# A change to a kernel

A Trainium2 kernel in Tile. Each change is traced through the code before it is run; then its result is given, and at the end why.

## The reference

~~~python
import numpy as np
import jax
import jax.numpy as jnp
def _softmax(x, axis=-1):
    return jax.nn.softmax(x, axis=axis)
def _gelu(x):
    return jax.nn.gelu(x, approximate=True)
def _silu(x):
    return jax.nn.silu(x)
def _sigmoid(x):
    return jax.nn.sigmoid(x)
def _layernorm(x, axis=-1, eps=1e-05):
    m = jnp.mean(x, axis=axis, keepdims=True)
    v = jnp.var(x, axis=axis, keepdims=True)
    return (x - m) / jnp.sqrt(v + eps)
def _scatter_add(tgt, idx, src, axis=0):
    return tgt.at[idx].add(src)
def _segment_sum(src, seg, n):
    return jax.ops.segment_sum(src, seg, n)
kernel_name = 'mk_gnn_preln_d1_gnn_r16_d8cdef'
def setup_inputs(seed: int=0):
    np.random.seed(seed)
    _w = jnp.asarray
    def _rec_inputs():
        import jax
        import jax.numpy as jnp
        _gk = jax.random.key(seed)
        x = -0.0002117 + 1 * jax.random.normal(jax.random.fold_in(_gk, 1), (625, 512), jnp.float32)
        _s = jax.random.randint(jax.random.fold_in(_gk, 2), (10000,), 0, 625, jnp.int32)
        _d = jax.random.randint(jax.random.fold_in(_gk, 3), (10000,), 0, 625, jnp.int32)
        _loop = jnp.arange(625, dtype=jnp.int32)
        src = jnp.concatenate([_s, _d, _loop])
        dst = jnp.concatenate([_d, _s, _loop])
        _o = jnp.argsort(dst, stable=True)
        src = src[_o]
        dst = dst[_o]
        edge_type_4 = jax.random.randint(jax.random.fold_in(_gk, 12), (20625,), 0, 4, jnp.int32)
        edge_weight = jax.random.uniform(jax.random.fold_in(_gk, 13), (20625,), jnp.float32, 0.0, 0.999995)
        return (x, src, dst, edge_type_4, edge_weight)
    x, src, dst, edge_type_4, edge_weight = _rec_inputs()
    def _L0_gnn_setup():
        import jax, jax.numpy as jnp
        import numpy as np
        DIM = 512
        NUM_REL = 4
        N_NODES = 3125
        N_EDGES = 10000
        def _layer_norm(x, g, b, eps=1e-05):
            mu = jnp.mean(x, axis=-1, keepdims=True)
            var = jnp.mean((x - mu) ** 2, axis=-1, keepdims=True)
            return (x - mu) * jax.lax.rsqrt(var + eps) * g + b
        key = jax.random.key(seed)
        ks = jax.random.split(key, 16)
        s = 1.0 / np.sqrt(DIM)
        inp = {'x': jax.random.normal(ks[0], (N_NODES, DIM), jnp.float32), 'edge_index': jax.random.randint(ks[1], (2, N_EDGES), 0, N_NODES, jnp.int32), 'edge_type': jax.random.randint(ks[2], (N_EDGES,), 0, NUM_REL, jnp.int32), 'edge_weight': jax.random.uniform(ks[3], (N_EDGES,), jnp.float32), 'W_self': jax.random.uniform(ks[4], (DIM, DIM), jnp.float32, -s, s), 'b_self': jnp.zeros((DIM,), jnp.float32), 'W_rel': jax.random.uniform(ks[5], (NUM_REL, DIM, DIM), jnp.float32, -s, s), 'b_rel': jnp.zeros((NUM_REL, DIM), jnp.float32), 'ln1_g': jnp.ones((DIM,), jnp.float32), 'ln1_b': jnp.zeros((DIM,), jnp.float32), 'ln2_g': jnp.ones((DIM,), jnp.float32), 'ln2_b': jnp.zeros((DIM,), jnp.float32), 'W_ffn1': jax.random.uniform(ks[6], (DIM, 2 * DIM), jnp.float32, -s, s), 'b_ffn1': jnp.zeros((2 * DIM,), jnp.float32), 'W_ffn2': jax.random.uniform(ks[7], (2 * DIM, DIM), jnp.float32, -1.0 / np.sqrt(2 * DIM), 1.0 / np.sqrt(2 * DIM)), 'b_ffn2': jnp.zeros((DIM,), jnp.float32)}
        return inp
    _L0_gnn_all = _L0_gnn_setup()
    _L0_gnn_in = {k: v for k, v in _L0_gnn_all.items() if k in ('W_self', 'b_self', 'W_rel', 'b_rel', 'ln1_g', 'ln1_b', 'ln2_g', 'ln2_b', 'W_ffn1', 'b_ffn1', 'W_ffn2', 'b_ffn2')}
    del _L0_gnn_all
    return {'x': x, 'src': src, 'dst': dst, 'edge_type_4': edge_type_4, 'edge_weight': edge_weight, 'L0_gnn_W_self': _L0_gnn_in['W_self'], 'L0_gnn_b_self': _L0_gnn_in['b_self'], 'L0_gnn_W_rel': _L0_gnn_in['W_rel'], 'L0_gnn_b_rel': _L0_gnn_in['b_rel'], 'L0_gnn_ln1_g': _L0_gnn_in['ln1_g'], 'L0_gnn_ln1_b': _L0_gnn_in['ln1_b'], 'L0_gnn_ln2_g': _L0_gnn_in['ln2_g'], 'L0_gnn_ln2_b': _L0_gnn_in['ln2_b'], 'L0_gnn_W_ffn1': _L0_gnn_in['W_ffn1'], 'L0_gnn_b_ffn1': _L0_gnn_in['b_ffn1'], 'L0_gnn_W_ffn2': _L0_gnn_in['W_ffn2'], 'L0_gnn_b_ffn2': _L0_gnn_in['b_ffn2']}
def reference(x, src, dst, edge_type_4, edge_weight, L0_gnn_W_self, L0_gnn_b_self, L0_gnn_W_rel, L0_gnn_b_rel, L0_gnn_ln1_g, L0_gnn_ln1_b, L0_gnn_ln2_g, L0_gnn_ln2_b, L0_gnn_W_ffn1, L0_gnn_b_ffn1, L0_gnn_W_ffn2, L0_gnn_b_ffn2):
    import jax
    import jax.numpy as jnp
    def _L0_gnn_ref(x, edge_index, edge_type, edge_weight, W_self, b_self, W_rel, b_rel, ln1_g, ln1_b, ln2_g, ln2_b, W_ffn1, b_ffn1, W_ffn2, b_ffn2):
        import jax, jax.numpy as jnp
        import numpy as np
        DIM = 512
        NUM_REL = 4
        N_NODES = 3125
        N_EDGES = 10000
        def _layer_norm(x, g, b, eps=1e-05):
            mu = jnp.mean(x, axis=-1, keepdims=True)
            var = jnp.mean((x - mu) ** 2, axis=-1, keepdims=True)
            return (x - mu) * jax.lax.rsqrt(var + eps) * g + b
        n = x.shape[0]
        src, dst = (edge_index[0], edge_index[1])
        xs = x[src]
        total_msg = jnp.zeros_like(xs)
        for r in range(NUM_REL):
            w_r = jnp.where(edge_type == r, edge_weight, 0.0)
            total_msg = total_msg + (xs @ W_rel[r] + b_rel[r]) * w_r[:, None]
        agg = jax.ops.segment_sum(total_msg, dst, num_segments=n)
        deg = jax.ops.segment_sum(edge_weight, dst, num_segments=n)
        agg = agg / jnp.maximum(deg, 1.0)[:, None]
        h = x @ W_self + b_self + agg
        x1 = _layer_norm(x + h, ln1_g, ln1_b)
        ffn = jax.nn.gelu(x1 @ W_ffn1 + b_ffn1, approximate=False) @ W_ffn2 + b_ffn2
        out = _layer_norm(x1 + ffn, ln2_g, ln2_b)
        return out
    edge_index = jnp.stack([src, dst])
    h = jnp.maximum(_layernorm(x, axis=-1), 0.0)
    x = x + _L0_gnn_ref(h, edge_index, edge_type_4, edge_weight, L0_gnn_W_self, L0_gnn_b_self, L0_gnn_W_rel, L0_gnn_b_rel, L0_gnn_ln1_g, L0_gnn_ln1_b, L0_gnn_ln2_g, L0_gnn_ln2_b, L0_gnn_W_ffn1, L0_gnn_b_ffn1, L0_gnn_W_ffn2, L0_gnn_b_ffn2)
    return x
_drawn_inputs = setup_inputs
def setup_inputs(seed=0):
    import zlib
    import numpy as np
    out = dict(_drawn_inputs(seed))
    spreads = {'L0_gnn_b_self': (0.0, 0.1),
     'L0_gnn_b_rel': (0.0, 0.1),
     'L0_gnn_ln1_g': (1.0, 0.2),
     'L0_gnn_ln1_b': (0.0, 0.1),
     'L0_gnn_ln2_g': (1.0, 0.2),
     'L0_gnn_ln2_b': (0.0, 0.1),
     'L0_gnn_b_ffn1': (0.0, 0.417),
     'L0_gnn_b_ffn2': (0.0, 0.1)}
    factors = {}
    for name, (base, spread) in spreads.items():
        noise = np.random.default_rng([zlib.crc32(name.encode()), seed]).standard_normal(out[name].shape)
        drawn = base * np.exp(spread * noise) if base else spread * noise
        out[name] = jnp.asarray(drawn.astype(out[name].dtype))
    for name, factor in factors.items():
        out[name] = (out[name] * factor).astype(out[name].dtype)
    return out
~~~

## The kernel

This version passes the check below. Parts that the changes do not touch are left out, as marked.

~~~python
from contextlib import ExitStack
import math
import concourse.bass as bass
import concourse.tile as tile
from concourse import mybir
from concourse.masks import make_identity
from concourse._compat import with_exitstack
F32 = mybir.dt.float32
F32R = mybir.dt.float32r
I32 = mybir.dt.int32
BF16 = mybir.dt.bfloat16
AF = mybir.ActivationFunctionType
ALU = mybir.AluOpType
P = 128
EG = 3
# ... lines 16 to 22 stand in the diff
        def edge_of(node, sign):
            q = min(node, n_nodes) / n_nodes
            return node * per_node + sign * (4.0 * math.sqrt(n_free * q * (1.0 - q)) + 1.0)
        self.window = []
        for j in range(n_tiles):
            lo = max((n for n in range(n_nodes) if edge_of(n, 1) <= j * P), default=0)
# ... lines 29 to 34 left out
        inner = [j for j in range(n_tiles) if set(self.blocks_of(j)) <= set(range(1, nb - 1))]
# ... lines 36 to 50 left out
    def lines(self):
        outer = [(b, [j for j, bs in enumerate(self.blocks) if bs == [b]]) for b in (0, len(self.first) - 1)]
        return [(b, t[0], min(len(t), most)) for (b, t), most in zip(outer, LINES)]
class Plan:
    class Op:
        pass
    BEHIND = 1.0
# ... lines 58 to 60 left out
    def op(self, engine, us, fn, after=(), take=(), give=(), lag=0.08, rank=None, order=False, level=None):
        o = Plan.Op()
        o.engine, o.us, o.fn, o.take, o.give, o.lag, o.rank, o.level = engine, us, fn, list(take), list(give), lag, rank, level
        if engine == "PE":
            o.lag = max(lag, Plan.BEHIND)
            o.us = us * Plan.LONGER
        o.after = [(a, a.us if order and a.engine == engine else a.us + (0.0 if a.engine == engine == "PE" else a.lag))
                   for a in after if a is not None]
        o.n, o.at, o.nexts, o.buffers = len(self.ops), None, [], {}
# ... lines 70 to 82 left out
    def times(self):
# ... lines 84 to 88 left out
        while left:
# ... lines 90 to 102 left out
            for o in can.values():
# ... lines 104 to 106 left out
                for k in o.take:
                    buffers[k] -= 1
                    if k in unused:
                        o.buffers.setdefault(k, []).append(unused[k].pop(0))
                for k in o.give:
                    k, of, at = (k, None, 0) if isinstance(k, str) else (*k, 0)[:3]
                    back.append((t + o.us + o.lag, k, of.buffers[k][at] if of else None))
# ... lines 114 to 123 left out
def gnn_layer(ctx, tc, x, edges, edge_line, edge_groups, w_self, w_rel, w_ffn1, w_ffn2, rows_in, bf1_in, out, n_edges):
    nc = tc.nc
    N, D = out.shape
    R = w_rel.shape[0]
    F = w_ffn1.shape[2]
    NT = edges.shape[2]
    NB = -(-N // P)
    NP = NB * P
    KD = D // P
# ... lines 133 to 136 left out
    NC = R * NB
    HOTS = 4
    OUTER = (0, NB - 1)
# ... lines 140 to 144 left out
    const = ctx.enter_context(tc.tile_pool(name="const", bufs=1))
# ... lines 146 to 150 left out
    ps_add = ctx.enter_context(tc.tile_pool(name="ps_add", bufs=1, space=bass.MemoryType.PSUM))
    mid = ctx.enter_context(tc.tile_pool(name="mid", bufs=1))
    own_buffers = {"ps": [ps.tile([P, D], F32, name=f"ps_{i}") for i in range(4)],
                   "add": [ps_add.tile([P, D], F32, name=f"add_{i}") for i in range(2)]}
# ... lines 155 to 163 left out
    early = early_stack.enter_context(tc.tile_pool(name="early", bufs=1))
    xs = const.tile([P, NB, D], F32, name="xs")
# ... lines 166 to 168 left out
    ws_sb = const.tile([P, KD, D], F32, name="ws_sb")
# ... lines 170 to 190 left out
        at = sum(n * P + 2 * NEAR + 1 for _, _, n in lines[:i])
# ... lines 192 to 227 left out
    bself_bc, g1_bc, b1_bc, g2_bc, b2_bc, bf2_bc = (
        rows[:, i * D:(i + 1) * D] for i in range(6))
    ident = const.tile([P, P], F32, name="ident")
# ... lines 231 to 235 left out
    INNER = NB - len(OUTER)
    xw = const.tile([P, 5, INNER], F32, name="xw")
    x_cols = const.tile([P, INNER, EG, 3], F32, name="x_cols")
    x_on = const.tile([P, INNER, EG - 1], F32, name="x_on")
# ... lines 240 to 247 left out
    before = early.tile([P, P], F32, name="before")
# ... lines 249 to 259 left out
    def aggregate(st, name, scaled=False):
# ... lines 261 to 263 left out
        if scaled:
            nc.vector.tensor_scalar(t[:, 0:1], mv[:, 1:2], EPS, RS ** -2, op0=ALU.add, op1=ALU.mult)
        else:
            nc.vector.tensor_scalar(t[:, 0:1], mv[:, 1:2], EPS, None, op0=ALU.add)
# ... lines 268 to 273 left out
    def turn(in_, name, n=KD):
        p = buffer("ps").rearrange("p (k q) -> p k q", q=P)
        for k in range(n):
            nc.tensor.transpose(p[:, k, :], in_[:, k * P:(k + 1) * P], ident)
# ... lines 278 to 282 left out
    hT = [const.tile([P, KD, P], F32, tag="T", name=f"hT_{b}", bufs=NB) for b in range(NB)]
    rx = const.tile([P, NB, 3], F32, name="rx")
    def pre_norm(i, mean):
        for c in (slice(0, D // 2), slice(D // 2, D)) if i == 0 else (slice(0, D),):
            nc.vector.tensor_scalar(z[:, i, c], xs[:, i, c], mean, 0.0, op0=ALU.subtract, op1=ALU.max)
        nc.vector.tensor_scalar(rx[:, i, 0:1], var_of[i], EPS, None, op0=ALU.add)
        rsqrt_pow(rx[:, i, :])
    var_of = {}
    def x_stats(i):
        st = work.tile([P, 2 if i == 0 else 1, 6], F32, tag="bn", name=f"st_x{i}", bufs=HOTS)
        w = D // st.shape[1]
        for h in range(st.shape[1]):
            nc.vector.bn_stats(st[:, h, :], xs[:, i, h * w:(h + 1) * w])
# ... lines 296 to 301 left out
    LA = 3
    CH = 2
    NL = NC - KEPT
    held = range(NL - LA * CH, NL)
    kept = {}
    stored = []
    def table_rows(r, i, between=None):
        c = r * NB + i
        cuts = (0, 3 * D // 4, D) if c == NC - 1 else (0, D)
        at = [slice(*h) for h in zip(cuts, cuts[1:])]
        p = [buffer("ps") for h in at]
        for p_, h in zip(p, at):
            for k in range(KD):
                if k == KD // 2 and between:
                    between()
                nc.tensor.matmul(p_[:, :h.stop - h.start], hT[i][:, k, :], wr_sb[r][:, k, h],
                                 start=(k == 0), stop=(k == KD - 1))
        if c >= NL:
            m = kept[c] = const.tile([P, D], F32, name=f"m_{c}")
        else:
# ... lines 322 to 324 left out
            m = kept["pair"][:, k, :]
            if c in held:
                kept[OUTER[0], c] = m
        row0 = r * NP + i * P
        for p_, h in zip(p, at):
            nc.vector.scalar_tensor_tensor(m[:, h], p_[:, :h.stop - h.start], rx[:, i, 1:2],
                                           brel_bc[:, r * D + h.start:r * D + h.stop], op0=ALU.mult, op1=ALU.add)
            stored.append(nc.sync.dma_start(table[row0:row0 + P, h], m[:, h]).ins)
    def self_part(i):
        p = []
        def half_of(k0):
            if k0 == 0:
                p.append(buffer("ps"))
            for k in range(k0, k0 + KD // 2):
# ... lines 339 to 345 stand in the diff
    src_f, dst_f, typ_f = fl[:, 0, :], fl[:, 1, :], fl[:, 2, :]
    wgt = ed[:, 3, :].bitcast(F32)
    row_i = const.tile([P, NT], I32, name="row_i")
    node_i = early.tile([P, 2, NT], I32, name="node_i")
    shift = early.tile([P, 2, NT], F32, name="shift")
    n_out = const.tile([1, 1], I32, name="n_out")
    lim = early.tile([P, 4, NT], F32, name="lim")
    limits = []
    for j in range(NT):
        b0, b1 = plan[j][0], plan[j][-1]
        limits.append(window(b0, j) if b0 == b1 == OUTER[1] else (b0 * P, (b1 + 1) * P))
# ... lines 357 to 362 left out
    def edge_columns():
        nc.vector.scalar_tensor_tensor(row_i, typ_f, float(NP), src_f, op0=ALU.mult, op1=ALU.add)
# ... lines 365 to 380 left out
    NE = sum(n for _, _, n in banked_blocks)
    GW = D // NC
# ... lines 383 to 394 left out
    key_row = node_row[:, :GW * NC]
    w2 = mid.tile([P, 2, NE], F32R, name="w2")
    def outer_columns():
        ki = key[:, 0:2, :].bitcast(I32)
        nc.vector.tensor_copy(fl, ed[:, 0:3, :])
        nc.vector.tensor_scalar(shift, fl[:, 0:2, :], float(ep.gap_at), float(ep.gap), op0=ALU.is_ge, op1=ALU.mult)
# ... lines 401 to 403 left out
        for b, j0, n in banked_blocks:
            to, at = slice(k, k + n), slice(j0, j0 + n)
# ... lines 406 to 414 left out
        for _, j0, n in banked_blocks:
            to, at = slice(k, k + n), slice(j0, j0 + n)
            nc.vector.scalar_tensor_tensor(key[:, 1, to], typ_f[:, at], float(NB), key[:, 1, to],
                                           op0=ALU.mult, op1=ALU.add)
            k += n
        nc.vector.scalar_tensor_tensor(key[:, 1, :], key[:, 2, :], float(NC), key[:, 1, :],
                                       op0=ALU.mult, op1=ALU.add)
    bank = {}
    def empty_bank(k):
        b, n0, n1 = bank_of[k]
        p, t = bank[b, n0], mid.tile([P, D], F32, tag="sum", name=f"sum_{b}_{n0}", bufs=SUM)
# ... lines 426 to 432 left out
        def added():
            if starts_:
                if both > n0:
                    nc.vector.tensor_add(t[:, :(both - n0) * NC].rearrange("p (n c) -> p n c", c=NC),
# ... lines 437 to 450 left out
    OD_W = max(window(b, j)[1] - window(b, j)[0] for k, (b, j) in enumerate(outer_tiles) if not first_of_bank(k))
    def node_hots(k0, n, box):
# ... lines 453 to 455 left out
        for k in range(k0, k0 + n):
# ... lines 457 to 463 left out
            nc.vector.tensor_scalar(ow[:, :(hi - lo) * NC], key_row[:, :(hi - lo) * NC], key[:, 1, k:k + 1],
                                    None, op0=ALU.is_equal)
            box[k] = ow
    def weighted_hots(k0, n, box):
        box["ohw"] = buffer("ohw")
        for k in range(k0, k0 + n):
            for part in range(2):
                nc.scalar.activation(box["ohw"][:, k - k0, part, :], box["oh"][:, k - k0, :], AF.Copy,
                                     scale=w2[:, part, k:k + 1].bitcast(F32))
    def last_of_bank(k):
        return k + 1 == NE or first_of_bank(k + 1)
    def outer_sum(k, k0, box):
# ... lines 476 to 479 left out
        for part in range(2):
            start = part == 0 and first_of_bank(k)
            end = n1 if start else hi
            nc.tensor.matmul(bank[b, n0][:, (lo - n0) * NC:(end - n0) * NC], box["ohw"][:, k - k0, part, :],
                             box[k][:, :(end - lo) * NC], start=start, stop=(last_of_bank(k) and part == 1))
    far = const.tile([P, 2 * len(lines)], F32, name="far")
    spill, place, found, weight, cell, line_f, line_key = [], [], [], [], [], [], []
    for b, _, n in lines:
        spill.append(early.tile([P, n], F32, name=f"spill_{b}"))
        nc.gpsimd.iota(spill[-1], pattern=[[1, n]], base=P * NC * P, channel_multiplier=n,
                       allow_small_or_imprecise_dtypes=True)
        for of, name in ((place, "place"), (found, "found"), (weight, "weight")):
            of.append(early.tile([P, n], F32, name=f"{name}_{b}"))
# ... lines 493 to 497 left out
    def line_columns(i, e):
        b, _, n = lines[i]
        own = slice(NEAR, NEAR + n)
        up = early.tile([P, 2, n + 2 * NEAR + 1], F32, tag="line_up", name=f"line_up{b}", bufs=1)
        nc.vector.tensor_copy(line_f[i], line[i][:, 0:3, :])
        nc.vector.tensor_scalar(up, line_f[i][:, 0:2, :], float(ep.gap_at), float(ep.gap), op0=ALU.is_ge, op1=ALU.mult)
        nc.vector.tensor_add(line_f[i][:, 0:2, :], line_f[i][:, 0:2, :], up)
        s, d, t = (line_f[i][:, f, :] for f in range(3))
        nc.vector.scalar_tensor_tensor(t, t, float(NP), s, op0=ALU.mult, op1=ALU.add)
        nc.vector.scalar_tensor_tensor(line_key[i], t, 1024.0, d, op0=ALU.mult, op1=ALU.add)
        part = early.tile([P, n], F32, tag="line_s", name=f"line_s{b}", bufs=1)
        at = early.tile([P, n], F32, tag="line_t", name=f"line_t{b}", bufs=1)
# ... lines 510 to 513 left out
        e.tensor_scalar(part, s[:, own], 0.5 - P / 2, 1.0 / P, op0=ALU.add, op1=ALU.mult)
        e.tensor_scalar(part, part, near, None, op0=ALU.add)
        e.tensor_scalar(part, part, -near, None, op0=ALU.add)
        e.tensor_scalar(to, s[:, own], float(NC * P - 1), None, op0=ALU.mult)
        e.tensor_add(to, to, d[:, own])
        e.tensor_add(to, to, t[:, own])
        e.tensor_scalar(part, part, float(P - P * NC * P), float(-b * P), op0=ALU.mult, op1=ALU.add)
        e.tensor_sub(part, part, spill[i])
        e.tensor_add(to, to, part)
    def line_check(i):
# ... lines 524 to 526 left out
        for k, at in enumerate((2 * NEAR + 1, NEAR + 1)):
            nc.vector.scalar_tensor_tensor(junk[:, k, :], d[:, NEAR:NEAR + n], 0.0, d[:, at:at + n], op0=ALU.add,
                                           op1=(ALU.is_equal, ALU.is_gt)[k], accum_out=far[:, 2 * i + k:2 * i + k + 1])
    def line_sums(i, k0, k1):
        n, at, key = k1 - k0, slice(k0, k1), line_key[i]
# ... lines 532 to 535 left out
        nc.vector.reduce_sum(earlier, same[:, :, :NEAR], axis=mybir.AxisListType.X)
        nc.vector.scalar_tensor_tensor(earlier, earlier, 0.0, found[i][:, at], op0=ALU.is_equal, op1=ALU.mult)
        nc.vector.tensor_mul(earlier, earlier, place[i][:, at])
        nc.vector.tensor_add(cell[i][:, at], earlier, spill[i][:, at])
        nc.vector.tensor_tensor(same[:, :, NEAR:], same[:, :, NEAR:],
# ... lines 541 to 552 stand in the diff
        scattered[i].append(s.ins)
    def wait_for(i, others, reason):
        for j in others:
            tc.add_manual_dep(i.ins, j.name, mybir.DependencyInfo(mybir.DependencyClass.Sync, mybir.DependencyReason.DATA),
                              reason=reason)
    def after_stores():
        wait_for(nc.gpsimd.memset(idle[:, :2], 0.0), [*stored[:NC - 1], *sum(scattered, [])], "rows are stored")
    def load_sums(i):
        b = lines[i][0]
        sums_w[b] = const.tile([P, NC, P], F32, name=f"sums_w{b}")
        wait_for(nc.scalar.dma_start(sums_w[b], cells[i][:P * NC * P, :].rearrange("(p c n) o -> p c (n o)", p=P, c=NC)),
                 scattered[i][:-1], "all cells are there")
    rdeg = const.tile([P, NB], F32, name="rdeg")
# ... lines 566 to 572 left out
    deg_at = [(slice(0, GROUP0), slice(0, GROUP0)), (slice(GROUP0, GROUP0 + GROUPS), None),
              (slice(GROUP0 + GROUPS, ND), slice(GROUP0 + EG * GROUPS, NT))]
    def degree_columns():
# ... lines 576 to 584 left out
        for to, of in deg_at:
            if of is None:
# ... lines 587 to 589 left out
            else:
                nc.vector.tensor_copy(rel[:, to], lim[:, 2, of])
                nc.vector.tensor_copy(whole[:, to], wgt[:, of])
# ... lines 593 to 601 left out
    def group_columns():
        first = grouped(dst_f)[:, :, 0:1].to_broadcast([P, GROUPS, EG - 1])
        nc.vector.scalar_tensor_tensor(wgt_g, grouped(dst_f)[:, :, 1:], 0.0, first, op0=ALU.add, op1=ALU.not_equal,
# ... lines 605 to 608 left out
        for b in range(1, NB - 1):
            n = ep.size[b]
            nc.vector.tensor_scalar(xw[:n, 0, b - 1:b], xw[:n, 4, 0:1], float(b * P), None, op0=ALU.add)
# ... lines 612 to 617 left out
    def degree_sums(j0, nj, oc, w3):
        for j in range(j0, j0 + nj):
            s = ep.starts[deg_tiles[j]]
            lo, hi = max(s, 0), min(s + W, NP)
            for q in range(lo // D, (hi - 1) // D + 1):
                a, z_ = max(lo, q * D), min(hi, (q + 1) * D)
                if q not in pdeg:
                    pdeg[q] = buffer("add")
# ... lines 626 to 631 left out
    def first_edges():
# ... lines 633 to 636 left out
        nc.vector.tensor_scalar(x_group, first[:, :INNER], -1.0, 0.0, op0=ALU.add, op1=ALU.max)
# ... lines 638 to 656 left out
        nc.vector.reduce_sum(x_deg, x_on, axis=mybir.AxisListType.X)
        nc.vector.tensor_add(rdeg[:, 1:NB - 1], rdeg[:, 1:NB - 1], x_deg)
        nc.vector.tensor_scalar(rdeg, rdeg, 1.0, None, op0=ALU.max)
# ... lines 660 to 713 left out
    def root_steps(box, first):
        def root():
            nc.scalar.activation(box["t"][:, 1:2], box["t"][:, 0:1], AF.Sqrt)
        def improve():
            v, y, a = (box["t"][:, j:j + 1] for j in range(3))
            nc.vector.reciprocal(y, y)
            nc.vector.scalar_tensor_tensor(a, y, v, y, op0=ALU.mult, op1=ALU.mult)
            nc.vector.scalar_tensor_tensor(y, a, 3.0, y, op0=ALU.subtract, op1=ALU.mult)
        return [("root", "ACT", 0.25, root, [first]), ("r3", "DVE", 0.55, improve, ["root", "a"])]
    def feed_forward(x1T_b, box, members, name, halves=False):
# ... lines 724 to 726 left out
        def up(f):
            pu = pus[f] = buffer("ps")
            for k in range(KD):
                nc.tensor.matmul(pu[:, :nn], w1_sb[:, k, f * P:(f + 1) * P], x1T_b()[:, k, :nn],
                                 start=(k == 0), stop=(k == KD - 1))
        def act(f):
            nc.scalar.activation(box["gT"][:, f, :nn], pus[f][:, :nn], AF.Gelu, bias=bf1[:, f:f + 1])
        def down(i):
            at, zi, xi, store = members[i]
            n = at.stop - at.start
            cols = [slice(*c) for c in zip(cuts, cuts[1:])] if halves else [slice(0, D)]
# ... lines 738 to 758 left out
            def centred():
                got["a"] = buffer("ow")
                nc.vector.scalar_tensor_tensor(got["a"], got["y"], got["mean"], g2_bc,
                                               op0=ALU.subtract, op1=ALU.mult)
            def scaled():
                for c in (slice(0, 5 * D // 8), slice(5 * D // 8, D)) if halves else cols:
                    nc.vector.scalar_tensor_tensor(got["y"][:, c], got["a"][:, c], got["t"][:, 1:2], xi[:, c],
                                                   op0=ALU.mult, op1=ALU.add)
                    store(got["y"], c)
            n_f = 4 if halves else 2
# ... lines 769 to 777 left out
            norm += [] if halves else rsqrt_steps(got, "mean")
            norm.append(("a", "DVE", 0.70, centred, ["mean"]))
            norm += root_steps(got, "mean") if halves else []
# ... lines 781 to 785 left out
        n, at = ep.size[b], ep.first[b]
# ... lines 787 to 791 left out
    MS = 8
    SPINS = 4
    OD = 4
    OD1 = 3
    OH = 3
    SUM = 3
# ... lines 798 to 804 stand in the diff
    GATHER = 1.26
# ... lines 806 to 815 stand in the diff
    later_groups = [(a, min(2, NE - a)) for a in range(0, NE, 2)]
    pieces = [(0, 0, FIRST_PIECE)]
    for i, (_, _, n) in enumerate(lines):
        pieces += [(i, k, min(k + PIECE, n)) for k in range(0 if i else FIRST_PIECE, n, PIECE)]
    columns = []
    own_buffers.update(od1=[mid.tile([P, GW * NC], F32R, name=f"od1_{i}") for i in range(OD1)],
                       od=[mid.tile([P, OD_W * NC], F32R, name=f"od_{i}") for i in range(OD)],
# ... lines 823 to 828 left out
    def next_columns():
        i, k0, k1 = pieces.pop(0)
        line_sums(i, k0, k1)
        columns.extend((i, k) for k in range(k0, k1))
    with tc.manual_schedule(engines={PE, DVE, ACT, mybir.EngineType.Pool}):
# ... lines 834 to 847 left out
        for r in range(R):
            for i in range(NB):
                step = r * NB + i
# ... lines 851 to 853 left out
                while hots and (hots[0][0] + 3 <= step or step == DEGREES_AT):
                    degree_sums(*hots.pop(0)[1])
                if step + 3 < NB:
                    pre_norm(step + 3, x_stats(step + 3))
                if step == LINE_AT:
# ... lines 859 to 865 stand in the diff
                if step == COLUMNS_OF_EDGES_AT:
                    outer_columns()
                    edge_columns()
                if step == COLUMNS_OF_EDGES_AT + 1:
                    group_columns()
# ... lines 871 to 881 stand in the diff
                    for g_bc in (g1_bc, g2_bc):
                        nc.vector.tensor_scalar(g_bc, g_bc, 1.0 / RS, None, op0=ALU.mult)
                if step == DEGREES_AT:
                    spread_rows = degree_end()
                if step == SPREAD_AT:
                    spread_rows()
                    for k in range(len(lines)):
                        line_check(k)
# ... lines 890 to 900 stand in the diff
    of_sum = {}
    for j in range(NT):
        if len(plan[j]) > 1 or plan[j][0] not in OUTER:
            of_sum.setdefault(tuple(plan[j]), []).append(j)
    order_of = sorted(of_sum, key=lambda bs: (not set(bs) & set(OUTER), -bs[0] if set(bs) & set(OUTER) else bs))
    inner = [b for b in range(NB) if b not in OUTER]
    together = [[OUTER[0]], [OUTER[1]]] + [[b] for b in inner]
    G = 4
    own_buffers["ms"] = [edge.tile([P, D], F32, name=f"ms_{i}", bufs=1) for i in range(MS)]
# ... lines 910 to 919 left out
    for n, b in enumerate((OUTER[0], OUTER[1], *inner)):
        first, second, added = self_part(b)
        rank = (2, 0.1 * n) if n < len(OUTER) else (5, n)
        s0 = op("PE", 1.735, first, take=["ps"], rank=rank)
        s = op("PE", 1.735, second, after=[s0], give=["T"], lag=0.25, rank=rank)
        own[b] = op("DVE", 0.68, added, after=[s], give=[("ps", s0)], rank=(0.6,) if b in OUTER else None, level=4.5)
# ... lines 926 to 928 left out
    def gather(j, ms):
        ms[j] = buffer("ms")
        nc.gpsimd.indirect_dma_start(
            out=ms[j], out_offset=None, in_=table[:, :],
            in_offset=bass.IndirectOffsetOnAxis(ap=row_i[:, j:j + 1], axis=0))
    def first_row(j, ms, box):
        box["sum"] = buffer("add")
        nc.scalar.activation(box["sum"], ms[j], AF.Copy, scale=wgt[:, j:j + 1])
    def high(j, box):
        box["high"] = edge.tile([P, D], F32R, tag="es", name=f"eh_{j}", bufs=ES)
        nc.scalar.copy(box["high"], box["sum"])
    def low(j, box):
        box["low"] = edge.tile([P, D], F32R, tag="es", name=f"el_{j}", bufs=ES)
        nc.vector.tensor_sub(box["low"], box["sum"], box["high"].bitcast(F32))
    def parted(k, units):
        return len(units[k]) > 1 and k % PARTED[1] < PARTED[0] and k + 3 < len(units)
    def row_added(j, ms, box, parts):
        k, q = divmod(j - GROUP0, EG)
        to = box["sum"]
        if q == EG - 1 and not parts:
            to = edge.tile([P, D], F32, tag="es", name=f"es_{j}", bufs=ES)
        nc.vector.scalar_tensor_tensor(to, ms[j], wgt_g[:, k, q - 1:q], box["sum"], op0=ALU.mult, op1=ALU.add)
        box["sum"] = to
    def edge_hots(bs, units, ohs):
# ... lines 953 to 957 left out
        else:
            for q, (j_,) in enumerate(units):
                nc.vector.tensor_scalar(ohs[0][:, q, :].bitcast(F32), row, d[:, j_:j_ + 1], wgt[:, j_:j_ + 1],
                                        op0=ALU.is_equal, op1=ALU.mult)
# ... lines 962 to 965 left out
    def edge_sum(bs, k, q, last, ohs, box, j):
        if k == 0:
            acc[bs] = ps_acc.tile([P, D], F32, tag="acc", name=f"acc{bs[0]}_{len(bs)}")
        if "low" in box:
            nc.tensor.matmul(acc[bs], ohs[0][:, q, :], box["high"], start=(k == 0), stop=False)
            nc.tensor.matmul(acc[bs], ohs[0][:, q, :], box["low"], start=False, stop=last)
        else:
            nc.tensor.matmul(acc[bs], ohs[0][:, q, :].bitcast(F32), box["sum"] if "sum" in box else ms[j],
                             start=(k == 0), stop=last)
    def add_first(b, q, ms):
        nc.vector.scalar_tensor_tensor(z[:, b, :], ms[-b, q], x_on[:, b - 1, q:q + 1], z[:, b, :], op0=ALU.mult, op1=ALU.add)
    def gather_first(b, q, ms):
        ms[-b, q] = buffer("ms")
        nc.gpsimd.indirect_dma_start(
            out=ms[-b, q], out_offset=None, in_=table[:, :],
            in_offset=bass.IndirectOffsetOnAxis(ap=x_row[:, b - 1, q:q + 1], axis=0))
    def add_to(b, of, rows_):
        nc.vector.scalar_tensor_tensor(z[rows_, b, :], of()[rows_, :], rdeg[rows_, b:b + 1], z[rows_, b, :],
                                       op0=ALU.mult, op1=ALU.add)
    def spin(n):
        p = ps_one.tile([P, D], F32, tag="one", name="spin")
        for _ in range(n):
            nc.tensor.matmul(p[:, :D // 2], zeros[:, D // 2:D // 2 + P], zeros[:, D // 2:], start=True, stop=True)
    H = P // 2
    ms = {}
    g_last, g_before, n = absorbed, None, 0
    for bs in order_of:
# ... lines 993 to 1000 left out
        for b in range(1, NB - 1):
            if bs == ((b, b + 1) if b < NB - 2 else (b,)):
                for q in range(EG - 1):
                    g_last = op("POOL", GATHER, lambda b=b, q=q: gather_first(b, q, ms), after=[g_last, first_ready],
                                take=["ms"], lag=LAND, order=True, rank=(0, n))
                    adds[b].append(op("DVE", 0.75, lambda b=b, q=q: add_first(b, q, ms), after=[g_last],
                                      give=[("ms", g_last)], lag=SLACK, rank=(0.3, n), level=0.05))
        for k, unit in enumerate(units):
# ... lines 1009 to 1016 left out
            for j in unit:
                g_before = g_last
                g_last = op("POOL", GATHER, lambda j=j: gather(j, ms), after=[g_last], take=["ms"], lag=LAND, order=True,
# ... lines 1020 to 1023 left out
            for q, (j, g) in enumerate(zip(unit, got)):
# ... lines 1025 to 1027 left out
                elif q == 0:
                    h = row0 = op("ACT", 0.69, lambda j=j, box=box: first_row(j, ms, box), after=[g],
                                  take=["add"], give=[("ms", g)], lag=SLACK, rank=rank)
                else:
                    parts = parted(k, units)
                    h = op("DVE", 0.75, lambda j=j, box=box, parts=parts: row_added(j, ms, box, parts), after=[g, h],
                           take=["es"] if whole and not parts else [],
                           give=[("ms", g)] + ([("add", row0)] if whole and not parts else []), lag=LATER, rank=rank)
                    h_last = h
                    if whole and parts:
                        h = op("ACT", 0.65, lambda j=j, box=box: high(j, box), after=[h], take=["es"], rank=rank)
                        h = op("DVE", 0.7, lambda j=j, box=box: low(j, box), after=[h], take=["es"], give=[("add", row0)], lag=0.6, rank=rank, level=0.7)
            end = unit is units[-1]
            parts = parted(k, units)
            m = op("PE", 0.47 if parts else 0.87,
                   lambda bs=bs, k=k, q=k - k0, end=end, ohs=ohs, box=box, j=unit[0]: edge_sum(bs, k, q, end, ohs, box, j),
                   after=[h, hots_op, m], take=["acc"] if k == 0 else [],
                   give=([("ms", got[0])] if len(unit) == 1 else ["es"] * (1 + parts)) + (["oh"] if unit is some[-1] else []), lag=0.25, rank=rank, level=0.25)
# ... lines 1046 to 1048 left out
        for q, b in enumerate(bs):
            half_ = slice(0, P) if len(bs) == 1 else slice(H, P) if q == 0 else slice(0, H)
# ... lines 1051 to 1053 left out
    def chunk_load(b, c, n):
        t = const.tile([P, CH, D], F32, tag="tr", name=f"tr_{b}_{c}", bufs=LA)
        kept.update({(b, c + k): t[:, k, :] for k in range(n)})
# ... lines 1057 to 1063 left out
    for i, (k0, n_) in enumerate(later_groups):
        box = {}
        rank = (0.55, i)
        big = sum(first_of_bank(k) for k in range(k0, k0 + n_))
# ... lines 1068 to 1077 left out
        for k in range(k0, k0 + n_):
# ... lines 1079 to 1084 left out
            bank_op = before_ if first else bank_op
            if last:
                steps = {}
                e = op("DVE", 0.38, lambda k=k, steps=steps: (steps.update(zip("ac", empty_bank(k))), steps["a"]()),
                       after=[before_, *banked[-1:]], rank=(0.5, i), level=0.25)
# ... lines 1090 to 1096 stand in the diff
            ld = op("SP", 0.3, lambda b=b, c=c, n=n: chunk_load(b, c, n), after=[ld], take=["tr"], lag=6.2, order=True,
                    rank=(0, i))
            here.update({(b, c + k): ld for k in range(n)})
        first, last = m[b] is None, i % NC == NC - 1
        m[b] = op("PE", 0.87, lambda b=b, c=c, first=first, last=last: chunk_sum(b, c, first, last),
                  after=[m[b], here.get((b, c)), *(banked if b == OUTER[1] else [])], take=["one"] if first else [],
                  give=["tr"] if c < NL and (c + NL) % CH == CH - 1 else [], lag=0.25, rank=(2, 2 + 0.01 * i), level=1.5)
        if i == 8:
            t = op("PE", 0.2, lambda: at_.update(copied=total_outside()), after=[m[b], first_ready], take=["ps"], lag=8.0, rank=(2, 2.085))
            t = op("DVE", 0.15, lambda: at_["copied"](), after=[t], give=[("ps", t)], lag=2.0, rank=(0.5,), level=4.5)
        if i == 2 * NC - 4:
            op("PE", 0.1, read_outside, after=[t, m[b]], rank=(2, 2.365))
    for b in OUTER:
        adds[b].append(op("DVE", 0.72, lambda b=b: add_to(b, lambda: acc[b,], slice(0, P)),
# ... lines 1111 to 1114 left out
    def copy_turned(p, b, k0, k1):
        if k0 == 0:
            x1T[b] = const.tile([P, KD, P], F32, tag="T", name=f"x1T_{b}", bufs=NB)
        nc.scalar.copy(x1T[b][:, k0:k1, :], p[k0][:, :k1 - k0, :])
    made_of = {}
    for b in range(NB):
# ... lines 1121 to 1123 left out
        for name, eng, us, fn, needs in steps:
            made[name] = op(eng, us, fn, after=[made[a] for a in needs] if needs else dep + [own[b]],
                            lag=1.0 if name == "x1" and b != inner[-1] else 0.08, take=["ow"] if name in ("a", "x1") else [],
                            give=[("ow", made["a"])] if name == "x1" else [],
                            rank=(0.4,) if b in OUTER and name != "bias" else None)
        p = {}
        parts_ = ((0, KD // 2), (KD // 2, KD)) if b == inner[-1] else ((0, KD),)
        for k0, k1 in parts_:
            t = op("PE", 0.46 / len(parts_), lambda got=got, p=p, b=b, k0=k0, k1=k1: p.update(
# ... lines 1133 to 1141 left out
    for blocks in together:
        members, n = [], 0
        last = blocks == together[-1]
        for b in blocks:
            nb_ = ep.size[b]
            members.append((slice(n, n + nb_), z[:, b, :], xs[:, b, :], lambda o, c, b=b: store_block(b, o, c)))
# ... lines 1148 to 1151 left out
        ups, downs = feed_forward(lambda b=blocks[0]: x1T[b], box, members, blocks[0], halves=last)
        gel = []
        for f, (up, act) in enumerate(ups):
# ... lines 1155 to 1159 left out
        if last:
            turned_g2 = [op("DVE", 0.4, lambda: nc.vector.tensor_scalar(g2_bc, g2_bc, -RS / 2, None, op0=ALU.mult),
                            after=turned_g2),
                         op("ACT", 1.5, lambda: nc.scalar.activation(root_of, ones, AF.Sqrt), after=gel)]
        for i, (parts, norm) in enumerate(downs):
# ... lines 1165 to 1185 left out
    for o in todo.ops:
        for k, n in o.buffers.items() if o.engine == "PRE" else ():
            assert n == [(met[k] + i) % len(own_buffers[k]) for i in range(len(n))]
            met[k] += len(n)
    with tc.If(at_["outside"] > 0):
# ... lines 1191 to 1194 left out
        nc.vector.tensor_scalar(g2_bc, g2_bc, -2 / RS, None, op0=ALU.mult)
        with tc.For_i(0, NT, 1) as j:
# ... lines 1197 to 1206 left out
            nc.vector.tensor_scalar(go, node_row, gw[:, 0:1], gw[:, 1:2],
                                    op0=ALU.is_equal, op1=ALU.mult)
# ... lines 1209 to 1217 left out
        with tc.For_i(0, NB, 1) as b:
            xb = buffer("ms")
# ... lines 1220 to 1222 left out
            mean, rt = aggregate(st, "x_again")
            rsqrt_pow(rt)
            zb = buffer("ms")
            nc.vector.tensor_scalar(zb, xb, mean, 0.0, op0=ALU.subtract, op1=ALU.max)
            nc.vector.tensor_add(xb, xb, b2_bc)
            hT_ = const.tile([P, KD, P], F32, tag="T", name="hT_again", bufs=NB)
            transposed(hT_, zb, "h_again")
# ... lines 1230 to 1237 stand in the diff
            nc.vector.tensor_copy(ext, z[:, bass.ds(b, 1), :].rearrange("p b d -> p (b d)"))
            nc.vector.scalar_tensor_tensor(zb, ext, rd, zb, op0=ALU.mult, op1=ALU.add)
            got = {}
            for _, _, _, step, _ in first_norm(zb, "again", got):
                step()
            x1T_ = const.tile([P, KD, P], F32, tag="T", name="x1T_again", bufs=NB)
            transposed(x1T_, got["x1"], "x1_again")
            box = {"gT": edge.tile([P, KF, P], F32, tag="gT", name="gT_again", bufs=GT)}
            ups, downs = feed_forward(
                lambda: x1T_, box,
                [(slice(0, P), zb, xb, lambda o, c: nc.sync.dma_start(out[bass.ds(b * NG, NG), :], o[:NG]))], "again")
# ... lines 1249 to 1251 left out
            for parts, norm in downs:
                for *_, step in parts:
                    step()
                for _, _, _, step, _ in norm:
                    if step:
                        step()
# ... lines 1258 to 1261 left out
def kernel(**inputs):
# ... lines 1263 to 1270 left out
    def tiled(v, fill):
        v = _np.concatenate([v, _np.full(nt * P - n_edges, fill, v.dtype)])
        v = v.reshape(nt, P).copy()
        at = slice(ep.group0, ep.group0 + EG * ep.groups)
# ... lines 1275 to 1287 left out
    for _, j0, n in ep.lines():
        part = slice(j0 * P, min((j0 + n) * P, n_edges))
# ... lines 1290 to 1303 left out
    for name, v in [("x", x), ("edges", edges), ("edge_line", edge_line), ("edge_groups", edge_groups), *((k, a[k]) for k in _WS), ("rows", rows), ("bf1", bf1)]:
        arrays[f"in_{name}_dram"] = v
        args.append(nc.dram_tensor(f"in_{name}_dram", v.shape, mybir.dt.from_np(v.dtype), kind="ExternalInput").ap())
    for i, (shape, dtype) in enumerate(_OUTS):
        dt = mybir.dt.from_np(_np.dtype(dtype))
        args.append(nc.dram_tensor(f"out_{i}_dram", shape, dt, kind="ExternalOutput").ap())
# ... lines 1310 to 1313 left out
~~~

## The check

Each version is built for the chip and then run in the instruction-level simulator with its race detector on. The run must end, and the outputs must be finite and agree with the reference within bounds. A version can fail by a data race, a semaphore race, a deadlock, NaN or inf, wrong values, a read of memory that it has not written, or a refusal by the build. The simulator fills memory that was never written with NaN and refuses most reads of bytes that still belong to an earlier tile. Tile gives a tile its slot at its first write; tiles of one tag take their slots in the order in which the code first writes them, while other ready work may be reordered; a deadlock over slots is found when the kernel is built.

## Change 1, to the kernel above

~~~diff
--- before.py
+++ after.py
@@ -16,7 +16,7 @@
 NEAR = 63
 PAUSE = 200
 PIECE = 8
-LINES = 999, 16
+LINES = 999, 12
 class EdgePlan:
     def __init__(self, n_nodes, n_tiles, n_free, nb):
         per_node = 1.0 + n_free / n_nodes
@@ -339,7 +339,7 @@
                 nc.tensor.matmul(p[0], hT[i][:, k, :], ws_sb[:, k, :],
                                  start=(k == 0), stop=(k == KD - 1))
         def added():
-            nc.vector.scalar_tensor_tensor(z[:, i, :], p[0], rx[:, i, 1:2], z[:, i, :],
+            nc.vector.scalar_tensor_tensor(z[:, i, :], p[0], rx[:, i, 1:2], bself_bc,
                                            op0=ALU.mult, op1=ALU.add)
         return (lambda: half_of(0)), (lambda: half_of(KD // 2)), added
     fl = const.tile([P, 3, NT], F32, name="fl")
@@ -541,12 +541,12 @@
                                 sliding(line[i][:, 3, :].bitcast(F32), NEAR + k0, n, NEAR + 1), op=ALU.mult)
         nc.vector.reduce_sum(weight[i][:, at], same[:, :, NEAR:], axis=mybir.AxisListType.X)
     scattered = [[] for _ in lines]
-    idle = const.tile([P, 2 * PAUSE], BF16, name="idle")
+    idle = const.tile([P, 32], BF16, name="idle")
     def scatter(i, k):
         s = nc.gpsimd.indirect_dma_start(
             out=cells[i][:, :], out_offset=bass.IndirectOffsetOnAxis(ap=cell[i][:, k:k + 1], axis=0),
             in_=weight[i][:, k:k + 1], in_offset=None)
-        nc.gpsimd.memset(idle[:, :PAUSE // 2], 0.0)
+        nc.gpsimd.memset(idle, 0.0)
         if scattered[i]:
             tc.declare_no_dep(s.ins, group=f"cells_{i}", reason="each cell is named once")
         tc.add_to_no_dep_group(f"cells_{i}", s.ins)
@@ -798,7 +798,7 @@
     WARM = 24
     ES = 8
     LAND = 3.6
-    ADDS_AT, HOTS_AT = (13, 15, 16), (17,)
+    HOTS_AT, SELF_AT = (15, 16, 17), 15
     OHS = 3
     OW = 5
     GT = 2
@@ -806,10 +806,10 @@
     SLACK = 1.2
     LATER = 0.3
     PARTED = 1, 2
-    PACE = 3.4
+    BEHIND = 5
     CELLS = 3.0
     FIRST_PIECE = 4
-    COLUMNS_AT, LINE_AT, DEGREE_HOTS_AT = (0, 2, 4, 9, 11, 12, 14), 10, (7, 8, 10, 11)
+    COLUMNS_AT, LINE_AT, DEGREE_HOTS_AT = (0, 2, 4, 8, 11, 12, 14), 10, (7, 9, 10, 11)
     COLUMNS_OF_EDGES_AT, LOAD_AT = 5, 16
     DEGREES_AT, SPREAD_AT, FIRST_AT = 13, 14, 15
     chunks = [(j0, min(DG, ND - j0)) for j0 in range(0, ND, DG)]
@@ -859,7 +859,7 @@
                     line_columns(1, nc.vector)
                 if step in COLUMNS_AT:
                     next_columns()
-                while columns and sum(len(s) for s in scattered) < PACE * (step + 1):
+                while len(columns) > (BEHIND if not pieces and step <= FIRST_AT else 0):
                     scatter(*columns.pop(0))
                 if step == LOAD_AT:
                     load_sums(0)
@@ -871,11 +871,10 @@
                     cols = degree_columns()
                 if step in DEGREE_HOTS_AT:
                     hots.append((step, degree_hots(*chunks[DEGREE_HOTS_AT.index(step)], *cols)))
-                if step in ADDS_AT:
-                    for b in range(*((0, 2), (2, 4), (4, NB))[ADDS_AT.index(step)]):
-                        nc.vector.scalar_tensor_tensor(z[:, b, :], z[:, b, :], rx[:, b, 1:2], bself_bc,
-                                                       op0=ALU.mult, op1=ALU.add)
-                        nc.vector.tensor_add(xs[:, b, :], xs[:, b, :], b2_bc)
+                if step == SELF_AT:
+                    for k in range(KD):
+                        w_k = ws_sb[:, k, k * P:(k + 1) * P]
+                        nc.vector.tensor_add(w_k, w_k, ident)
                 if step in HOTS_AT:
                     pre_hots(HOTS_AT.index(step))
                 if (r, i) == (3, 0):
@@ -890,11 +889,14 @@
                 if step == FIRST_AT:
                     first_edges()
                     load_first_edges()
+                    while columns:
+                        scatter(*columns.pop(0))
                 if step == R * NB - 3:
                     total_outside = count_outside()
             later_loads(r)
-        while columns:
-            scatter(*columns.pop(0))
+        assert not columns
+        for b in range(NB):
+            nc.gpsimd.tensor_add(xs[:, b, :], xs[:, b, :], b2_bc)
         assert not pieces and len(DEGREE_HOTS_AT) == len(chunks)
     early_stack.close()
     edge = ctx.enter_context(tc.tile_pool(name="edge", bufs=3))
@@ -1090,7 +1092,7 @@
                 banked.append(op("ACT", 1.05, lambda steps=steps: steps["c"](), after=[e], give=[("ps", bank_op)], rank=(2, i), level=4.5))
     m, ld, t, here = {b: None for b in OUTER}, None, None, {}
     stay = range(NL, NC)
-    for i, (b, c) in enumerate([(OUTER[0], c) for c in (*held, *stay, *range(held[0]))]
+    for i, (b, c) in enumerate([(OUTER[0], c) for c in (NC - 2, *held, *stay[:-2], NC - 1, *range(held[0]))]
                                + [(OUTER[1], c) for c in (*range(NL), *stay)]):
         if (b, c) not in here and c < NL and (b, c) not in kept:
             n = CH - (c + NL) % CH
@@ -1230,8 +1232,7 @@
             pz = buffer("ps")
             for k in range(KD):
                 nc.tensor.matmul(pz, hT_[:, k, :], ws_sb[:, k, :], start=(k == 0), stop=(k == KD - 1))
-            nc.vector.tensor_add(zb, zb, pz)
-            nc.vector.scalar_tensor_tensor(zb, zb, rt[:, 1:2], bself_bc, op0=ALU.mult, op1=ALU.add)
+            nc.vector.scalar_tensor_tensor(zb, pz, rt[:, 1:2], bself_bc, op0=ALU.mult, op1=ALU.add)
             rd = work.tile([P, 1], F32, tag="rd", name="rd")
             nc.vector.tensor_copy(rd, dg[:, bass.ds(b, 1)])
             ext = buffer("ms")
~~~

### Trace

1. The diff, in order.
   - `LINES` goes from 999, 16 to 999, 12. This affects `lines`, `pieces`, and through unprinted code `banked_blocks` and `NE`.
   - `added()` now writes `z[:, i, :] = p[0]*rx + bself_bc`. Before, it accumulated on z.
   - `idle` shrinks to [128, 32] BF16, and the memset after each scatter covers all of it.
   - `ADDS_AT` is dropped. `HOTS_AT` has three steps and `SELF_AT = 15` is new.
   - `PACE` becomes `BEHIND = 5`. `COLUMNS_AT` and `DEGREE_HOTS_AT` each move one entry.
   - The scatter loop has a new condition.
   - The self scaling and the xs add are removed, and ident is added onto the diagonal blocks of `ws_sb`.
   - At `FIRST_AT` the remaining columns are drained. After the loop an assert and five GpSimd adds of `b2_bc` to xs are issued.
   - The chunk order of `OUTER[0]` changes.
   - The fallback loop computes zb from pz alone.

2. Pieces. N is 625 and NT is 162. Block 0 owns the tiles that end before its edge boundary minus four deviations. With 128 nodes that is (4224 - 229)/128, about 31 tiles. The pieces of line 0 are (0,4), (4,12), (12,20), (20,28), (28,31), which is five. Line 1 had `range(0, 16, 8)`, two pieces; with 12 it has (0,8) and (8,12), still two. The total of seven equals the seven entries of `COLUMNS_AT`, so `assert ... not pieces` can hold. Piece 5, the first of line 1, is taken at step 12, after `line_columns(1, nc.vector)` at `LINE_AT` 10.

3. Algebra of the self term. Before, z became h·rx + bself, then gained (h@W)·rx. Now `w_k = ws_sb[:, k, k*P:(k+1)*P]` names rows k·128+p and columns k·128..k·128+127, exactly the diagonal block, and `ident` is [P, P] F32. All four k give W + I. The matmul `hT[i][:, k, :]` with `ws_sb[:, k, :]` then yields h@W + h, and `p[0]*rx + bself` equals the old sum. One operand is in PSUM and the others are in SBUF, so the VectorE limit of one PSUM tensor input holds. `w_k` and `ident` start on partition 0.

4. Does any reader of `ws_sb` want plain W? The printed readers are `self_part`, planned after the schedule block, and the fallback's pz matmul, which drops its own `tensor_add(zb, zb, pz)`. Both expect W + I. The load of `ws_sb` is not printed; step 15 follows `later_loads(0)` to `later_loads(2)`. If the load stood only in `later_loads(3)` it would come too late, and this cannot be settled from the printed lines.

5. Does overwriting z lose anything? `transposed` into hT happens before the plan, so the old z is spent. The danger is the additions. `add_first` has `after=[g_last]` only and does `z = ms*x_on + z`. The dependency on `own[b]` is stated only in `dep + [own[b]]` for the norm. With accumulation the two could come in either order; now `add_first` must come after `own[b]`, or its rows vanish.

6. Which order results? Code order comes from the list schedule of `Plan.times`. For block 1 the gathers of `gather_first` stand in the chain at bs (1, 2). By `order_of` that is after (3,4), (0,1) and (1,). Those hold roughly 4, 4 and 24 tiles, and 32 gathers at `GATHER` 1.26 give about 40 µs. Blocks 2 and 3 come about another 44 and 54 µs later.
   The self part of block 1 is two PE ops of 1.735 at rank (5, 2), lower priority than the chunk sums at rank 2. Forty chunk sums of 0.87 are 35 µs, but loads with lag 6.2 and three `tr` slots hold them back. Edge units use PE for 0.87, or 0.47 when parted, per three gathers, and for 0.87 per gather where a unit is a single tile. PE therefore has gaps, and an op ready from the start fits one well before 40 µs. Its DVE op `own[1]` has no rank and level 4.5, whose meaning is in left-out lines. The likely order is own first, but no printed edge forces it.

7. Outer blocks: `own[b]` carries rank (0.6,) and level 4.5, and the self matmuls rank (2, 0.1n), against chunk sums at (2, 2+0.01i) with level 1.5. `add_to` waits for twenty chunk sums or for an `acc`, so it comes after them in practice. If it does not, the same loss applies.

8. Scatter loop. While `pieces` is non-empty the bound is 0, so everything is issued. At step 14 pieces empties and its last four columns may stay, within the bound of five. At step 15 the drain `while columns: scatter(...)` takes them. From step 16 there is nothing. `load_sums(0)` at `LOAD_AT` 16 waits on `scattered[0][:-1]`; all entries of line 0 exist by then, and the last one remains an ordinary tracked dependency on the cells. `assert not columns` holds.

9. `idle`: `after_stores` uses `idle[:, :2]`, within 32. `memset(idle, 0.0)` stays inside the tile. No printed line reads a wider slice.

10. GpSimd adds on xs: both inputs and the output are SBUF, which GpSimd can reach. The VectorE readers of xs in `pre_norm` and `x_stats` are earlier in code, so Tile places the WAR wait. The later reader `xi[:, c]` in `scaled` gets a RAW wait. b2 is added once. In the fallback, xb adds b2 itself to a fresh load. Consecutive Pool instructions touch each partition with its own core, so the cross-core staleness warning does not apply.

11. Chunk order. `stay = range(NL, NC)`, and the list is NC-2, held, NL..NC-3, NC-1, 0..held[0]-1. With KEPT at least 2 every chunk occurs once, twenty in all, so `i % NC == NC - 1` still marks the last. The held pairs keep their order, so `tr` slots are given back in first-written order. KEPT is not printed; at 1 there would be a duplicate.

12. `HOTS_AT` of three calls `pre_hots(0..2)`, six tiles in `later_groups` of two. The slots are OH 3, OD1 3, OD 4. A bank holds 512 // 20 = 25 nodes against a window of some 17 nodes and a stride of about 4, so a bank takes about three tiles. Six tiles then need 2 or 3 `od1` and 3 or 4 `od`, within the counts. The body of `pre_hots` is left out.

13. `DEGREE_HOTS_AT` (7, 9, 10, 11): sums fall at 10, 12, 13, 13, before `degree_end` at 13. At most three are live, under `len(chunks)`, which is 4.

14. Weighing. The riskiest new access is the overwrite of z in `added()` against `add_first`, ordered only by the plan; if it fails, the values are finite and wrong. No line closes it outright; the 32 gathers ahead of block 1 make the good order likely. The `ws_sb` load and KEPT come next. All printed arithmetic, counts and slots agree, so the forecast is a pass, with wrong values as the main alternative.

Verdict before the run: it passes the check (chance of passing: 69 in 100).

### Result

The version gave wrong values.

~~~text
output 0 (625, 512): relative error 7.451e-02 (under 2e-2 is asked for); farthest at (251, 511): -1.9190990924835205 for -0.717103898525238
~~~

## Trying a fix

Steps 5 and 7 name this overwrite. Output row 251 lies in an inner block; the error, 1.2 at column 511, is likely a whole edge sum from `add_to`, erased when `added()` stored `bself_bc` plus the product. The repair must make these additions commute again, by seeding `z`.

~~~diff
--- before.py
+++ after.py
@@ -340,5 +340,5 @@
                                  start=(k == 0), stop=(k == KD - 1))
         def added():
-            nc.vector.scalar_tensor_tensor(z[:, i, :], p[0], rx[:, i, 1:2], bself_bc,
+            nc.vector.scalar_tensor_tensor(z[:, i, :], p[0], rx[:, i, 1:2], z[:, i, :],
                                            op0=ALU.mult, op1=ALU.add)
         return (lambda: half_of(0)), (lambda: half_of(KD // 2)), added
@@ -898,4 +898,5 @@
         for b in range(NB):
             nc.gpsimd.tensor_add(xs[:, b, :], xs[:, b, :], b2_bc)
+            nc.gpsimd.tensor_copy(z[:, b, :], bself_bc)
         assert not pieces and len(DEGREE_HOTS_AT) == len(chunks)
     early_stack.close()
~~~

Each `z` block is seeded with `bself_bc` after its last transpose in code order and before any planned operation. The self part, `add_first` and `add_to` then all accumulate, so their order no longer matters. The identity folded into `ws_sb` still supplies h. Five Pool copies need no new tile or PSUM access, and Tile orders them against readers and writers. The remaining risk is a left-out reader of the old `z`, or a second fault behind this one. Chance of passing: 85 in 100.

The patched version passed the check.

The run confirms the patched version in the simulator; it was not run on a chip. Seeding `z` with `bself_bc` and reading it again in `added()` cures the fault: every printed writer in the plan accumulates. It gives up the change's store without a read of `z` and puts five Pool copies in front of the plan. The fold into `ws_sb` stays. That `add_to` supplied the lost term remains a guess at left-out lines. Making the additions commute was one repair, not the only one: a dependency of every other writer of `z` on `own[b]` would also keep the terms.

## Why change 1 failed

A sum whose terms are added in any order needs its base in place before the first term, or a first-writer test; a plain store in the middle drops whatever came earlier. The rule comes from the code. Nothing printed puts `add_first` or the inner `add_to` behind `own[b]`; `own[b]` appears as a dependency only in `dep + [own[b]]`, for the norm. The plan emits operations in the order it times them, and the inner self matmuls carry rank `(5, n)`, so an edge sum can be emitted first.

Before the change the base was complete before the plan ran (`z*rx + bself_bc` in the `ADDS_AT` block) and `added()` read z, so the additions commuted.

The loss is in the emitted program order, which Tile's dependencies preserve, so a chip would compute the same wrong rows (not run).

The trace in hindsight. Step 5 named the fault: `add_first` must come after `own[b]`, "or its rows vanish". Step 6 let it go by an estimate and ended on "no printed edge forces it". That estimate covered `add_first` of the inner blocks, block 1's about 40 µs in, and no `add_to` of an inner block.

`order_of` puts groups touching `OUTER` first, so (3, 4) and (0, 1) head the chain. By the trace's own figure of roughly four tiles, one gather each, the first such sum needs about four gathers, some 5 µs with `GATHER` 1.26, and the second about eight, some 10 µs. For a group of two blocks, `half_` is `slice(H, P) if q == 0 else slice(0, H)`, so those sums likely also go into halves of inner blocks 3 and 1; the call that uses `half_` is left out. Against that stood self matmuls ranked (5, n). These two early sums do not explain row 251, though. It lies near the border of blocks 1 and 2, outside the halves named, so its first additions come only after the groups (3, 4) and (0, 1) and the gathers of (1,), by step 6's counts about 32 gathers or 40 µs. Its loss means that the store in `added()` for its block was emitted later still, so step 6's likely order, "own first", did not hold for every addition of that block. Step 7 looked only at outer blocks, and its "comes after them in practice" was again an estimate with no printed edge behind it.

Step 14 repeated that no line closes the overwrite, yet forecast a pass. The doubts about the `ws_sb` load and KEPT in steps 4 and 11 were not faults: the patched version leaves both as they are and passed.

To carry over. When a read-modify-write of an accumulator becomes a plain write inside a rank-driven schedule, list every other writer and require an explicit dependency edge, a first-writer test or a base seeded before the schedule; a time estimate does not order them.
